# A change to a kernel

A Trainium2 kernel in Tile for eight cores. Each change is traced through the code before it is run; then its result is given, and at the end why.

## The inputs

From the reference program:

~~~python
kernel_name = 'mk_prb_d1_jaxref_r8_b4c78d'
~~~

The reference program's inputs, by name, type and shape, before any split over the cores:

~~~text
L0_attn_x: bfloat16 [1, 1024, 512]
L0_attn_in_proj_w: bfloat16 [18560, 512]
L0_attn_conv_w: bfloat16 [10240, 1, 4]
L0_attn_conv_b: bfloat16 [10240]
L0_attn_dt_bias: bfloat16 [128]
L0_attn_A_log: bfloat16 [128]
L0_attn_D: bfloat16 [128]
L0_attn_norm_w: bfloat16 [8192]
L0_attn_out_proj_w: bfloat16 [512, 8192]
L0_ffn_base_W: bfloat16 [512, 512]
L0_ffn_router_W: bfloat16 [8, 512]
L0_ffn_lora_A: bfloat16 [8, 512, 16]
L0_ffn_lora_B: bfloat16 [8, 16, 512]
~~~

## The kernel

This version passes the check below.

~~~python
from concourse import mybir
import concourse.bass as bass
from concourse.kernels.custom_comms.mesh import tile_mesh_einops_device, tile_mesh_allgather_device
BF = mybir.dt.bfloat16
F32 = mybir.dt.float32
AF = mybir.ActivationFunctionType
OP = mybir.AluOpType
AX = mybir.AxisListType
GRP = [list(range(8))]
EPS = 1e-5
NB, TB = 4, 256
NZ = 8
NBIG = 11
NWARM = 16
NQ = 4
def input_shard_spec():
    ax = ("core_a", "core_b", "hbm")
    return {
        "L0_attn_dt_bias": (ax,),
        "L0_attn_A_log": (ax,),
        "L0_attn_D": (ax,),
        "L0_attn_norm_w": (ax,),
        "L0_attn_out_proj_w": (None, ax),
        "L0_ffn_base_W": (ax, None),
        "L0_ffn_lora_B": (None, None, ax),
    }
def kernel(tc, ins, outs):
    nc = tc.nc
    out = outs[0]
    x = ins["L0_attn_x"]
    W = ins["L0_attn_in_proj_w"]
    pid = nc.sync.partition_id()
    pg = nc.gpsimd.partition_id()
    with (
        tc.sbuf_pool(name="cst", bufs=1) as cst,
        tc.sbuf_pool(name="wk", bufs=2) as wk,
        tc.psum_pool(name="pm", bufs=2) as pm,
        tc.psum_pool(name="pd", bufs=2) as pd,
        tc.tile_pool(name="dr", bufs=1, space=bass.MemoryType.DRAM) as dr,
    ):
        mmc = [0]
        def mmps(dtype=F32, n=512):
            mmc[0] += 1
            return pm.tile([128, n], dtype, tag=f"mm{mmc[0] % 2}", name="mm", bufs=1)
        def big():
            return wk.tile([128, 2590], BF, tag="big", name="big", bufs=NBIG)
        x_sb = cst.tile([128, NZ, 512], BF, name="x_sb")
        for q in range(4):
            nc.scalar.dma_start(out=x_sb[:, 2 * q:2 * q + 2, :], in_=x[0, 256 * q:256 * q + 256, :].rearrange("(q p) d -> p q d", p=128))
        WT = cst.tile([128, 4, 2304], BF, name="WT")
        WX = cst.tile([128, 4, 224], BF, name="WX")
        for a, n in ((0, 256), (256, 256), (512, 512)):
            nc.sync.dma_start_transpose(out=WT[:, :, a:a + n], in_=W[bass.ds(pid * 1024 + (8192 + a), n), :])
        nc.sync.dma_start_transpose(out=WT[:, :, 1024:1152], in_=W[bass.ds(pid * 128 + 16384, 128), :])
        nc.sync.dma_start_transpose(out=WT[:, :, 1152:1280], in_=W[bass.ds(pid * 128 + 17408, 128), :])
        nc.sync.dma_start_transpose(out=WX[:, :, 192:208], in_=W[bass.ds(pid * 16 + 18432, 16), :])
        nc.sync.dma_start_transpose(out=WX[:, :, 128:192], in_=ins["L0_ffn_base_W"][:, :])
        NST = 10 + 8
        stage = cst.tile([NST, 128], BF, name="stage")
        cb = ins["L0_attn_conv_b"]
        cw = ins["L0_attn_conv_w"]
        cwst = big()[0:10, 0:512].rearrange("p (c k) -> p c k", k=4)
        rst = big()[0:8, 0:512]
        Dst = cst.tile([8, 2], BF, name="Dst")
        alog = cst.tile([128, 16], BF, name="alog")
        dtb = cst.tile([128, 16], BF, name="dtb")
        lB = cst.tile([128, 64], BF, name="lB")
        xcol = cst.tile([128, NZ, 64], BF, name="xcol")
        def params_a():
            nc.gpsimd.dma_start(out=stage[0:8, :], in_=cb[bass.ds(pg * 1024, 1024)].rearrange("(a c) -> a c", c=128))
            nc.gpsimd.dma_start(out=stage[8:10, :], in_=cb[8192:10240].rearrange("(a g c) -> a g c", a=2, c=128)[:, bass.ds(pg, 1), :].rearrange("a g c -> a (g c)"))
            nc.gpsimd.dma_start(out=cwst[0:8, :, :], in_=cw[bass.ds(pg * 1024, 1024), 0, :].rearrange("(a c) k -> a c k", c=128))
            nc.gpsimd.dma_start(out=cwst[8:10, :, :], in_=cw[8192:10240, 0, :].rearrange("(a g c) k -> a g c k", a=2, c=128)[:, bass.ds(pg, 1), :, :].rearrange("a g c k -> a (g c) k"))
            nc.gpsimd.dma_start(out=rst, in_=ins["L0_ffn_router_W"][:, :])
        def params_l(k):
            nc.gpsimd.dma_start(
                out=WX[:, k, 0:128].rearrange("p (e r) -> p e r", e=8),
                in_=ins["L0_ffn_lora_A"][:, 128 * k:128 * k + 128, :].rearrange("e p r -> p e r"),
            )
        def params_b():
            nc.gpsimd.dma_start(out=dtb[:], in_=ins["L0_attn_dt_bias"][None, :].to_broadcast([128, 16]))
            nc.gpsimd.dma_start(out=alog[:], in_=ins["L0_attn_A_log"][None, :].to_broadcast([128, 16]))
            nc.gpsimd.dma_start(out=stage[10:18, :], in_=ins["L0_attn_norm_w"][:].rearrange("(a c) -> a c", c=128))
            nc.gpsimd.dma_start(out=Dst[:], in_=ins["L0_attn_D"][:].rearrange("(a c) -> a c", c=2))
            nc.gpsimd.dma_start(out=lB[:], in_=ins["L0_ffn_lora_B"][:, :, :].rearrange("e r c -> (e r) c"))
            nc.gpsimd.dma_start(out=xcol[:], in_=x[0, :, bass.ds(pg * 64, 64)].rearrange("(z p) c -> p z c", p=128))
        xnT = cst.tile([128, 4, NZ * 128], BF, name="xnT")
        def ln_alloc():
            return wk.tile([128, 2, 2], F32, name="mv", bufs=4), wk.tile([128, 2], F32, name="rs", bufs=4)
        def ln_half(q, j, m):
            st = wk.tile([128, 6], F32, name="st")
            nc.vector.bn_stats(out=st[:], in_=x_sb[:, 2 * q + j, :])
            nc.vector.bn_aggr(out=m[0][:, j, :], in_=st[:])
        def ln_fin(m):
            nc.vector.tensor_scalar(m[1][:], m[0][:, :, 1], EPS, None, op0=OP.add)
            nc.gpsimd.tensor_tensor(m[1][:], m[1][:], mhalf[:], op=OP.pow)
        def ln_stats(q):
            m = ln_alloc()
            ln_half(q, 0, m)
            ln_half(q, 1, m)
            ln_fin(m)
            return m
        def ln_norm(q, mv, rs):
            for j in range(2):
                t = 2 * q + j
                nc.vector.tensor_scalar(x_sb[:, t, :], x_sb[:, t, :], mv[:, j, 0:1], rs[:, j:j + 1], op0=OP.subtract, op1=OP.mult)
                pt_ = mmps(BF, 512)
                for k in range(4):
                    nc.tensor.transpose(out=pt_[:, 128 * k:128 * k + 128], in_=x_sb[:, t, 128 * k:128 * k + 128], identity=ident[:])
                nc.scalar.activation(xnT[:, :, 128 * t:128 * t + 128], pt_[:].rearrange("p (k t) -> p k t", k=4), AF.Copy)
        us = {}
        hsc = {}
        sg = {}
        xTs = {}
        BT = cst.tile([128, NB, 2, 128], BF, name="BT")
        GRPS = ((0, 4), (4, 4), (8, 2))
        def pair():
            return pd.tile([128, 4, TB], F32, tag="df", name="df")
        def u_start(b):
            u = big()[:].rearrange("p (c t) -> p c t", c=10)
            us[b] = u
            if b == 0:
                nc.vector.memset(u[:, :, 0:3], 0.0)
            else:
                nc.vector.tensor_copy(u[:, :, 0:3], us[b - 1][:, :, TB:TB + 3])
        def u_grp(b, gi):
            t0 = TB * b
            c0, n = GRPS[gi]
            ps = pair()
            for j in range(n):
                ct = c0 + j
                for k in range(4):
                    nc.tensor.matmul(ps[:, j, :], lhsT=WT[:, k, 128 * ct:128 * ct + 128], rhs=xnT[:, k, t0:t0 + TB], start=(k == 0), stop=(k == 3))
            if b < 1:
                nc.scalar.activation(us[b][:, c0:c0 + n, 3:3 + TB], ps[:, 0:n, :], AF.Copy)
            else:
                nc.vector.tensor_copy(us[b][:, c0:c0 + n, 3:3 + TB], ps[:, 0:n, :])
        def ph_u(b):
            if b:
                u_start(b)
            for gi in range(3):
                u_grp(b, gi)
        stks = {}
        def ph_stk(b):
            u = us[b]
            for i in range(4):
                st_ = big()
                sv = st_[:, 0:2560].rearrange("p (c t) -> p c t", c=10)
                stks[b, i] = sv
                for k in range(4):
                    eng = nc.sync if b < 1 or k < 2 or (b == 1 and i < 2) else nc.gpsimd
                    eng.dma_start(out=sv[32 * k:32 * k + 32, :, :], in_=u[32 * i:32 * i + 32, :, k:k + TB])
        cvc = [0]
        def cvps():
            cvc[0] += 1
            t_ = pm.tile([128, 512], F32, tag="y", name="cv") if cvc[0] % 2 else mmps()
            return t_[:].rearrange("p (c t) -> p c t", c=2)
        def conv_grp(b, gi):
            if gi == 4:
                hsc[b] = wk.tile([128, 10, TB], BF, name="hsc", bufs=4)
            h = hsc[b]
            c0, n = 2 * gi, 2
            ps = cvps()
            for j in range(n):
                ct = c0 + j
                for i in range(4):
                    nc.tensor.matmul(ps[32 * i:32 * i + 32, j, :], lhsT=CW[:, 4 * ct + i, :], rhs=stks[b, i][:, ct, :], start=True, stop=True, tile_position=(0, 32 * i))
            for j in range(n):
                ct = c0 + j
                nc.scalar.activation(h[:, ct, :], ps[:, j, :], AF.Silu, bias=par[:, ct:ct + 1])
        def ph_xT(b):
            h = hsc[b]
            nc.sync.dma_start_transpose(out=BT[:, b, :, :], in_=h[:, 8, :])
            xT = big()[:, 0:2048].rearrange("p (c t) -> p c t", c=16)
            xTs[b] = xT
            nc.sync.dma_start_transpose(out=xT, in_=h[:, 0:8, :].rearrange("p c t -> p (c t)"))
        CBs = {}
        def ph_cb(b):
            h = hsc[b]
            pc = mmps()
            for zz in range(2):
                cs = slice(128 * zz, 128 * zz + 128)
                nc.tensor.matmul(pc[:, cs], lhsT=h[:, 8, cs], rhs=h[:, 9, cs], start=True, stop=True)
            cb_ = wk.tile([128, 2, 128], BF, name="CBm", bufs=4)
            nc.vector.tensor_copy(cb_[:], pc[:, 0:256].rearrange("p (z s) -> p z s", z=2))
            for zz in range(2):
                CBs[2 * b + zz] = cb_[:, zz, :]
        xdts = {}
        xws = {}
        def ph_xw(z):
            xw = wk.tile([128, 16, 64], BF, name="xw", bufs=7)
            xws[z] = xw
            nc.gpsimd.tensor_tensor(xw[:], xdts[z][:], ex3[:, 0, z, :, None].to_broadcast([128, 16, 64]), op=OP.mult)
        def gate_t(b, qd):
            t0 = TB * b
            ps = cvps()
            for j in range(2):
                c0 = 1280 + 128 * (2 * qd + j)
                for k in range(4):
                    nc.tensor.matmul(ps[:, j, :], lhsT=WT[:, k, c0:c0 + 128], rhs=xnT[:, k, t0:t0 + TB], start=(k == 0), stop=(k == 3))
            th = wk.tile([128, 8, 2, 64], BF, tag="pt", name="th")[:].rearrange("p a b c -> p (a b c)").bitcast(F32).rearrange("p (a t) -> p a t", a=2)
            nc.scalar.activation(th, ps, AF.Tanh, scale=0.5)
            nc.vector.scalar_tensor_tensor(sg[b][:, 2 * qd:2 * qd + 2, :], th, 1.0, ps, op0=OP.add, op1=OP.mult)
        def ph_q(b, cts=(0, 1, 2, 3, 4, 5, 6, 7)):
            h = hsc[b]
            for ct in cts:
                if b == 3 and ct >= 4:
                    nc.vector.tensor_scalar(h[:, ct, :], h[:, ct, :], par[:, 18 + ct:19 + ct], 0.5, op0=OP.mult, op1=OP.mult)
                else:
                    nc.vector.tensor_scalar(h[:, ct, :], h[:, ct, :], par[:, 18 + ct:19 + ct], None, op0=OP.mult)
            hv = h[:, cts[0]:cts[-1] + 1, :]
            nc.vector.tensor_tensor(hv, hv, sg[b][:, cts[0]:cts[-1] + 1, :], op=OP.mult)
        def ph_xdt(b, zzs=(0, 1)):
            for zz in zzs:
                z = 2 * b + zz
                xv = xTs[b].rearrange("p (c z) q -> p c z q", z=2)[:, :, zz, :].rearrange("p c (e q) -> p c e q", e=2)
                xdt = wk.tile([128, 16, 64], BF, name="xdt", bufs=8)
                xdts[z] = xdt
                nc.vector.tensor_tensor(xdt[:].rearrange("p (c e) q -> p c e q", e=2), xv, dt[:, z, :].rearrange("p (c e) -> p c e", e=2)[:, :, :, None].to_broadcast([128, 8, 2, 64]), op=OP.mult)
        def gate_grp(b, gp):
            t0 = TB * b
            if gp == 0:
                sg[b] = wk.tile([128, 8, TB], BF, name="sg", bufs=4)
            ps = pair()
            for j in range(4):
                c0 = 1280 + 128 * (4 * gp + j)
                for k in range(4):
                    nc.tensor.matmul(ps[:, j, :], lhsT=WT[:, k, c0:c0 + 128], rhs=xnT[:, k, t0:t0 + TB], start=(k == 0), stop=(k == 3))
            nc.scalar.activation(sg[b][:, 4 * gp:4 * gp + 4, :], ps[:], AF.Silu)
        exs = cst.tile([128, NZ, 24], F32, name="exs")
        exb = cst.tile([128, NZ, 192], BF, name="exb")
        def extras(t):
            ps = mmps()
            for k in range(4):
                nc.tensor.matmul(ps[:, 0:216], lhsT=xnT[:, k, 128 * t:128 * t + 128], rhs=WX[:, k, 0:216], start=(k == 0), stop=(k == 3))
            nc.vector.tensor_copy(exs[:, t, :], ps[:, 192:216])
            nc.scalar.activation(exb[:, t, :], ps[:, 0:192], AF.Copy)
        WoS = x_sb
        def nc_wos():
            nc.sync.dma_start_transpose(out=WoS[:], in_=ins["L0_attn_out_proj_w"][:, :])
        with tc.manual_schedule():
            wz = big()
            nc.vector.memset(wz[:, 0:512], 0.0)
            u_start(0)
            ident = cst.tile([128, 128], BF, name="ident")
            nc.gpsimd.memset(ident[:], 1.0)
            nc.gpsimd.affine_select(out=ident[:], in_=ident[:], pattern=[[-1, 128]], compare_op=OP.is_equal, fill=0.0, base=0, channel_multiplier=1)
            mhalf = cst.tile([128, 2], F32, name="mhalf")
            nc.gpsimd.memset(mhalf[:], -0.5)
            pz = pm.tile([128, 512], F32, tag="y", name="pz")
            def warm(n):
                for _ in range(n):
                    nc.tensor.matmul(pz[:], lhsT=wz[:, 0:128], rhs=wz[:, 0:512], start=True, stop=True)
            warm(NWARM)
            params_a()
            dmod = cst.tile([128, 32], BF, name="dmod")
            for g in range(4):
                nc.vector.tensor_copy(dmod[32 * g:32 * g + 32, :], ident[32 * g:32 * g + 32, 32 * g:32 * g + 32])
            sel = big()[:, 0:512].rearrange("p (i k r) -> p i k r", i=4, k=4)
            nc.vector.tensor_copy(sel, ident[:].rearrange("p (i r) -> p i r", i=4)[:, :, None, :].to_broadcast([128, 4, 4, 32]))
            m0 = ln_stats(0)
            params_l(0)
            m1 = ln_alloc()
            ln_half(1, 0, m1)
            ln_norm(0, *m0)
            ln_half(1, 1, m1)
            ln_fin(m1)
            params_l(1)
            params_l(2)
            m2 = ln_stats(2)
            u_grp(0, 0)
            u_grp(0, 1)
            ln_norm(1, *m1)
            params_l(3)
            m3 = ln_stats(3)
            params_b()
            u_grp(0, 2)
            ph_stk(0)
            nc.sync.dma_start_transpose(out=WT[:, :, 1280:2304], in_=W[bass.ds(pid * 1024, 1024), :])
            ln_norm(2, *m2)
            ln_norm(3, *m3)
            tri = cst.tile([128, 128], F32, name="tri")
            nc.gpsimd.memset(tri[:], 1.0)
            nc.gpsimd.affine_select(out=tri[:], in_=tri[:], pattern=[[1, 128]], compare_op=OP.is_ge, fill=0.0, base=0, channel_multiplier=-1)
            trig = cst.tile([128, 128], F32, name="trig")
            nc.gpsimd.memset(trig[:], 1.0)
            nc.gpsimd.affine_select(out=trig[:], in_=trig[:], pattern=[[-1, 128]], compare_op=OP.is_gt, fill=0.0, base=0, channel_multiplier=1)
            ones32 = cst.tile([128, 128], F32, name="ones32")
            nc.gpsimd.memset(ones32[:], 1.0)
            ones1 = cst.tile([128, 1], BF, name="ones1")
            nc.gpsimd.memset(ones1[:], 1.0)
            pref = cst.tile([128, 8], F32, name="pref")
            for e in range(8):
                nc.gpsimd.memset(pref[:, e:e + 1], float(8 - e))
            pr = mmps(BF, 512)
            for k in range(4):
                nc.tensor.transpose(out=pr[:, 8 * k:8 * k + 8], in_=rst[:, 128 * k:128 * k + 128], identity=ident[:8, :8])
            nc.vector.tensor_copy(WX[:, :, 208:216], pr[:, 0:32].rearrange("p (k e) -> p k e", k=4))
            pp = mmps(BF, 1024)
            nc.tensor.transpose(out=pp[:, 0:NST], in_=stage[:], identity=ident[:NST, :NST])
            Dex = cst.tile([8, 2, 64], BF, name="Dex")
            nc.vector.tensor_copy(Dex[:], Dst[:, :, None].to_broadcast([8, 2, 64]))
            nc.tensor.transpose(out=pp[:, 18:26], in_=Dex[:].rearrange("p a b -> p (a b)"), identity=ident[:8, :8])
            for k in range(4):
                nc.tensor.transpose(out=pp[:, 32 + 10 * k:42 + 10 * k], in_=cwst[:, :, k], identity=ident[:10, :10])
            par = cst.tile([128, 26], F32, name="par")
            nc.vector.tensor_copy(par[:], pp[:, 0:26])
            cwc = cst.tile([128, 4, 10], BF, name="cwc")
            nc.vector.tensor_copy(cwc[:], pp[:, 32:72].rearrange("p (k c) -> p k c", k=4))
            pw = mmps()
            for i in range(4):
                nc.tensor.matmul(pw[:, 40 * i:40 * i + 40], lhsT=sel[:, i, :, :], rhs=cwc[:], start=True, stop=True)
            W4 = cst.tile([128, 10, 4], BF, name="W4")
            for k in range(4):
                s = slice(32 * k, 32 * k + 32)
                nc.vector.tensor_copy(W4[s, :, :].rearrange("p c i -> p i c"), pw[s, 0:160].rearrange("p (i k c) -> p i k c", i=4, k=4)[:, :, k, :])
            for t in range(NZ):
                extras(t)
            u_start(1)
            v = cst.tile([128, NZ, 16], F32, name="v")
            nc.vector.tensor_tensor(v[:], exs[:, :, 0:16], dtb[:, None, :].to_broadcast([128, NZ, 16]), op=OP.add)
            na = cst.tile([128, NZ, 16], F32, name="na")
            nc.vector.scalar_tensor_tensor(na[:], v[:], -1.0, v[:], op0=OP.mult, op1=OP.min)
            Aex = cst.tile([128, 16], F32, name="Aex")
            nc.scalar.activation(Aex[:], alog[:], AF.Exp)
            nc.scalar.activation(na[:], na[:], AF.Exp)
            nc.scalar.activation(na[:], na[:], AF.Ln, bias=1.0)
            u_grp(1, 0)
            CW = cst.tile([128, 40, 32], BF, name="CW")
            nc.vector.tensor_tensor(CW[:], W4[:].rearrange("p c i -> p (c i)")[:, :, None].to_broadcast([128, 40, 32]), dmod[:, None, :].to_broadcast([128, 40, 32]), op=OP.mult)
            u_grp(1, 1)
            u_grp(1, 2)
            nc_wos()
            La = cst.tile([128, 2, NZ, 128], BF, name="La")
            nc.gpsimd.memset(La[0:64], 0.0)
            nc.gpsimd.memset(La[64:128], 1.0)
            for lh in range(2):
                nc.gpsimd.affine_select(out=La[0:64, lh, 0, :], in_=La[0:64, lh, 0, :], pattern=[[-1, 128]], compare_op=OP.is_ge, fill=-3.0e38, base=64 * lh, channel_multiplier=1)
            nc.gpsimd.tensor_copy(La[0:64, :, 1:NZ, :], La[0:64, :, 0:1, :].to_broadcast([64, 2, NZ - 1, 128]))
            oh = cst.tile([128, 128], BF, name="oh")
            nc.gpsimd.tensor_copy(oh[0:64, 0:64], ident[0:64, 0:64])
            nc.gpsimd.tensor_copy(oh[0:64, 64:128], ident[0:64, 0:64])
            nc.gpsimd.memset(oh[64:128, :], -1.0)
            nc.gpsimd.affine_select(out=oh[64:128, 0:16], in_=oh[64:128, 0:16], pattern=[[-3, 16]], compare_op=OP.is_ge, fill=0.0, base=-3, channel_multiplier=1)
            nc.gpsimd.affine_select(out=oh[64:128, 0:16], in_=oh[64:128, 0:16], pattern=[[3, 16]], compare_op=OP.is_ge, fill=0.0, base=5, channel_multiplier=-1)
            Ras = []
            for i in range(2):
                Ra = cst.tile([128, 16, 128], BF, name=f"Ra{i}")
                nc.gpsimd.tensor_copy(Ra[0:64], oh[0:64, None, :].to_broadcast([64, 16, 128]))
                nc.gpsimd.tensor_copy(Ra[64:128], oh[64:128, 0:16, None].to_broadcast([64, 16, 128]))
                Ras.append(Ra)
            ph_stk(1)
            dt = cst.tile([128, NZ, 16], F32, name="dt")
            nc.vector.scalar_tensor_tensor(dt[:], v[:], 0.0, na[:], op0=OP.max, op1=OP.add)
            nc.vector.tensor_scalar(dt[:], dt[:], 100.0, None, op0=OP.min)
            Adt = cst.tile([128, NZ, 16], F32, name="Adt")
            nc.vector.scalar_tensor_tensor(Adt[:], dt[:], -1.0, Aex[:, None, :].to_broadcast([128, NZ, 16]), op0=OP.mult, op1=OP.mult)
            Adf = Adt[:].rearrange("p z h -> p (z h)")
            conv_grp(0, 4)
            conv_grp(0, 0)
            u_start(2)
            u_grp(2, 0)
            dgD = cst.tile([128, 8, 128], BF, name="dgD")
            for ct in range(8):
                nc.vector.tensor_scalar(dgD[:, ct, :], ident[:], par[:, 18 + ct:19 + ct], None, op0=OP.mult)
            conv_grp(0, 1)
            conv_grp(0, 2)
            u_grp(2, 1)
            conv_grp(0, 3)
            u_grp(2, 2)
            pa = mmps()
            nc.tensor.matmul(pa[:, 0:128], lhsT=Adf, rhs=tri[:], start=True, stop=True)
            nc.tensor.matmul(pa[:, 128:256], lhsT=trig[:], rhs=Adf, start=True, stop=True)
            nc.tensor.matmul(pa[:, 256:384], lhsT=ones32[:], rhs=Adf, start=True, stop=True)
            a32 = cst.tile([128, 128], F32, name="a32")
            acc = cst.tile([128, 256], F32, name="acc")
            nc.vector.tensor_copy(a32[:], pa[:, 0:128])
            nc.vector.tensor_copy(acc[:], pa[:, 128:384])
            P3 = cst.tile([128, 3, 128], BF, name="P3")
            r1 = cst.tile([128, 128], F32, name="r1")
            hi_of = lambda t_: t_[:].bitcast(BF).rearrange("p (l two) -> p l two", two=2)[:, :, 1]
            nc.vector.tensor_copy(P3[:, 0, :], hi_of(a32))
            nc.vector.tensor_tensor(r1[:], a32[:], P3[:, 0, :], op=OP.subtract)
            nc.vector.tensor_copy(P3[:, 1, :], hi_of(r1))
            nc.vector.tensor_tensor(P3[:, 2, :], r1[:], P3[:, 1, :], op=OP.subtract)
            ex3 = cst.tile([128, 2, NZ, 16], F32, name="ex3")
            nc.scalar.activation(ex3[:].rearrange("p a z h -> p (a z h)"), acc[:], AF.Exp)
            eA = cst.tile([128, 128], BF, name="eA")
            nc.scalar.activation(eA[:], a32[:], AF.Exp)
            u_start(3)
            for gi in range(3):
                u_grp(3, gi)
            dp = dr.tile([128, 3, 128], BF, name="dp")
            dpe = dr.tile([128, 128], BF, name="dpe")
            dpv = dp[:].rearrange("(z h) q l -> (h q) z l", z=NZ)
            dpw = dp[:].rearrange("(z h) q l -> z q h l", z=NZ)
            ph_stk(2)
            nc.sync.dma_start(out=dp[:], in_=P3[:])
            nc.sync.dma_start(out=dpe[:], in_=eA[:])
            def ra_load(z):
                nc.sync.dma_start(out=Ras[z % 2][64:67, :, :], in_=dpw[z])
            ph_cb(0)
            conv_grp(1, 4)
            conv_grp(1, 0)
            conv_grp(1, 1)
            gate_grp(0, 0)
            conv_grp(1, 2)
            conv_grp(1, 3)
            ph_xT(0)
            ph_stk(3)
            lg = exs[:, :, 16:24]
            shp = [128, NZ, 8]
            def rt(name, s=shp):
                return cst.tile(list(s), F32, name=name)
            m1 = rt("m1", (128, NZ)); m2 = rt("m2", (128, NZ)); km = rt("km", (128, NZ))
            key = rt("key"); s1 = rt("s1"); s2 = rt("s2"); l2 = rt("l2")
            e21 = rt("e21", (128, NZ)); w1 = rt("w1", (128, NZ)); w2 = rt("w2", (128, NZ))
            bc = lambda t_: t_[:, :, None].to_broadcast(shp)
            prb = pref[:, None, :].to_broadcast(shp)
            nc.vector.tensor_reduce(out=m1[:], in_=lg, axis=AX.X, op=OP.max)
            nc.vector.tensor_tensor(key[:], lg, bc(m1), op=OP.is_equal)
            nc.vector.tensor_tensor(key[:], key[:], prb, op=OP.mult)
            nc.vector.tensor_reduce(out=km[:], in_=key[:], axis=AX.X, op=OP.max)
            nc.vector.tensor_tensor(s1[:], key[:], bc(km), op=OP.is_equal)
            nc.vector.scalar_tensor_tensor(l2[:], s1[:], -3.0e38, lg, op0=OP.mult, op1=OP.add)
            nc.vector.tensor_reduce(out=m2[:], in_=l2[:], axis=AX.X, op=OP.max)
            nc.vector.tensor_tensor(e21[:], m2[:], m1[:], op=OP.subtract)
            nc.scalar.activation(e21[:], e21[:], AF.Tanh, scale=0.5)
            nc.vector.tensor_tensor(key[:], l2[:], bc(m2), op=OP.is_equal)
            nc.vector.tensor_tensor(key[:], key[:], prb, op=OP.mult)
            nc.vector.tensor_reduce(out=km[:], in_=key[:], axis=AX.X, op=OP.max)
            nc.vector.tensor_tensor(s2[:], key[:], bc(km), op=OP.is_equal)
            nc.vector.tensor_scalar(w1[:], e21[:], -1.0, 1.0, op0=OP.mult, op1=OP.add)
            nc.vector.tensor_scalar(w2[:], e21[:], 1.0, None, op0=OP.add)
            nc.vector.tensor_tensor(s1[:], s1[:], bc(w1), op=OP.mult)
            nc.vector.tensor_tensor(s2[:], s2[:], bc(w2), op=OP.mult)
            nc.vector.tensor_tensor(s1[:], s1[:], s2[:], op=OP.add)
            midw = wk.tile([128, NZ, 128], BF, tag="xdt", name="midw", bufs=8)
            for z in range(NZ):
                nc.gpsimd.tensor_tensor(midw[:, z, :].rearrange("p (e r) -> p e r", e=8), exb[:, z, 0:128].rearrange("p (e r) -> p e r", e=8), s1[:, z, :, None].to_broadcast([128, 8, 16]), op=OP.mult)
            for ct in range(8):
                nc.vector.tensor_scalar(WoS[:, ct, :], WoS[:, ct, :], par[:, 10 + ct:11 + ct], None, op0=OP.mult)
            gate_grp(0, 1)
            ph_cb(1)
            for lh in range(2):
                nc.sync.dma_start(out=La[67:115, lh, :, :], in_=dpv)
            for z in range(2):
                ra_load(z)
            ph_xT(1)
            ph_xdt(0)
            ph_xw(0)
            ph_xw(1)
            conv_grp(2, 4)
            conv_grp(2, 0)
            gate_grp(1, 0)
            conv_grp(2, 1)
            conv_grp(2, 2)
            conv_grp(2, 3)
            ph_cb(2)
            ph_xT(2)
            ph_q(0)
            gate_grp(1, 1)
            pt_ = mmps(BF, 1024)
            for z in range(NZ):
                nc.tensor.transpose(out=pt_[:, 128 * z:128 * z + 128], in_=midw[:, z, :], identity=ident[:])
            midT = wk.tile([128, 1024], BF, tag="xdt", name="midT", bufs=8)
            nc.vector.tensor_copy(midT[:, 0:1024], pt_[:])
            gate_grp(2, 0)
            pi = mmps()
            for z in range(NZ):
                nc.tensor.matmul(pi[:, 64 * z:64 * z + 64], lhsT=midT[:, 128 * z:128 * z + 128], rhs=lB[:], start=True, stop=True)
            ffx = cst.tile([128, NZ, 64], F32, name="ffx")
            nc.vector.tensor_tensor(ffx[:], pi[:].rearrange("p (z c) -> p z c", z=NZ), exb[:, :, 128:192], op=OP.add)
            nc.gpsimd.tensor_tensor(ffx[:], ffx[:], xcol[:], op=OP.add)
            ph_xdt(1)
            ph_xw(2)
            ph_xw(3)
            conv_grp(3, 4)
            conv_grp(3, 0)
            gate_grp(2, 1)
            conv_grp(3, 1)
            conv_grp(3, 2)
            conv_grp(3, 3)
            gate_grp(3, 0)
            ph_q(1)
            ph_cb(3)
            ph_xT(3)
            WTf = WT[:].rearrange("p k c -> p (k c)")
            Es = {}
            Ms = {}
            Css = {}
            pts = {}
            rgs = {}
            ys = {}
            g2s = {}
            st8 = {"S": None, "Sd": None}
            def eab(z):
                return WTf[:, 2048 * (z % 2):2048 * (z % 2) + 2048]
            def eab_load(z):
                nc.sync.dma_start(out=eab(z), in_=dpe[16 * z:16 * z + 16, :].rearrange("h l -> (h l)")[None, :].to_broadcast([128, 2048]))
            def exps(z, hgs=(0, 1)):
                if 0 in hgs:
                    E = big()
                    Es[z] = E[:, 0:2048].rearrange("p (h l) -> p h l", h=16)
                Ev = Es[z]
                Ra = Ras[z % 2]
                for hg in hgs:
                    df = pair()
                    dv = df[:].rearrange("p (a b) t -> p a (b t)", a=2)
                    for lh in range(2):
                        nc.tensor.matmul(dv[:, lh, :], lhsT=La[0:115, lh, z, :], rhs=Ra[0:115, 8 * hg:8 * hg + 8, 64 * lh:64 * lh + 64], start=True, stop=True)
                    nc.scalar.activation(Ev[:, 8 * hg:8 * hg + 8, :].rearrange("p h (a l) -> p a h l", a=2), dv.rearrange("p a (h l) -> p a h l", h=8), AF.Exp)
                if 1 in hgs and z + 2 < NZ:
                    ra_load(z + 2)
            def mk(z, part):
                b, zz = divmod(z, 2)
                if part == 0:
                    M = big()
                    Mv = M[:, 0:2048].rearrange("p (h l) -> p h l", h=16)
                    Ms[z] = Mv
                    nc.vector.tensor_tensor(Mv, Es[z], CBs[z][:, None, :].to_broadcast([128, 16, 128]), op=OP.mult)
                elif z > 0:
                    Cs = WTf[:, 4096 + 2048 * (z % 2):6144 + 2048 * (z % 2)].rearrange("p (h l) -> p h l", h=16)
                    Css[z] = Cs
                    ev = eab(z).rearrange("p (h l) -> p h l", h=16)
                    cv = hsc[b][:, 9, 128 * zz:128 * zz + 128][:, None, :].to_broadcast([128, 16, 128])
                    n = 8 if z <= NQ else 16
                    nc.vector.tensor_tensor(Cs[:, 0:n, :], ev[:, 0:n, :], cv[:, 0:n, :], op=OP.mult)
            def mkp(z):
                if 0 < z <= NQ:
                    b, zz = divmod(z, 2)
                    Cs = WTf[:, 4096 + 2048 * (z % 2):6144 + 2048 * (z % 2)].rearrange("p (h l) -> p h l", h=16)
                    ev = eab(z).rearrange("p (h l) -> p h l", h=16)
                    cv = hsc[b][:, 9, 128 * zz:128 * zz + 128][:, None, :].to_broadcast([128, 8, 128])
                    nc.gpsimd.tensor_tensor(Cs[:, 8:16, :], ev[:, 8:16, :], cv, op=OP.mult)
            pyz = {}
            def ymm(z):
                b, zz = divmod(z, 2)
                cs = slice(128 * zz, 128 * zz + 128)
                h = hsc[b]
                pys = [pm.tile([128, 4, 128], F32, tag="y", name="py") for _ in range(2)]
                pyz[z] = pys
                dg = z >= NQ
                if dg:
                    for ct in range(8):
                        nc.tensor.matmul(pys[ct // 4][:, ct % 4, :], lhsT=dgD[:, ct, :], rhs=h[:, ct, cs], start=(ct % 4 == 0), stop=False, skip_group_check=True)
                for ct in range(8):
                    py = pys[ct // 4]
                    for e in range(2):
                        hd = 2 * ct + e
                        nc.tensor.matmul(py[64 * e:64 * e + 64, ct % 4, :], lhsT=xdts[z][:, hd, :], rhs=Ms[z][:, hd, :], start=(not dg and ct % 4 == 0), stop=(z == 0 and ct % 4 == 3), tile_position=(0, 64 * e), skip_group_check=True)
                if z > 0:
                    S = Ss[z - 1]
                    for ct in range(8):
                        py = pys[ct // 4]
                        for e in range(2):
                            hd = 2 * ct + e
                            nc.tensor.matmul(py[64 * e:64 * e + 64, ct % 4, :], lhsT=S[:, hd, :], rhs=Css[z][:, hd, :], start=False, stop=(ct % 4 == 3), tile_position=(0, 64 * e), skip_group_check=True)
            def gated(z):
                b, zz = divmod(z, 2)
                cs = slice(128 * zz, 128 * zz + 128)
                y = xnT[:, z % 2, :].rearrange("p (c t) -> p c t", c=8)
                ys[z] = y
                for hf in range(2):
                    yh, gh = y[:, 4 * hf:4 * hf + 4, :], sg[b][:, 4 * hf:4 * hf + 4, cs]
                    if b == 3 and hf == 1:
                        nc.vector.scalar_tensor_tensor(yh, pyz[z][hf][:], 0.5, gh, op0=OP.mult, op1=OP.mult)
                    else:
                        nc.vector.tensor_tensor(yh, pyz[z][hf][:], gh, op=OP.mult)
                if z < NQ:
                    nc.vector.tensor_tensor(y, y, hsc[b][:, 0:8, cs], op=OP.add)
                g2 = xnT[:, 2 + z % 2, :].rearrange("p (c t) -> p c t", c=8)
                g2s[z] = g2
                nc.scalar.activation(g2, y, AF.Square)
            Ss = {}
            Sds = {}
            def states(z):
                b, zz = divmod(z, 2)
                Sn = wk.tile([128, 16, 64], BF, name="S")
                for hf in range(2):
                    pst = mmps()
                    nc.tensor.matmul(pst[:], lhsT=BT[:, b, zz, :], rhs=xws[z][:, 8 * hf:8 * hf + 8, :], start=True, stop=True)
                    o = Sn[:, 8 * hf:8 * hf + 8, :]
                    pv = pst[:].rearrange("p (h q) -> p h q", h=8)
                    if z == 0:
                        nc.vector.tensor_copy(o, pv)
                    else:
                        nc.vector.tensor_tensor(o, pv, Sds[z - 1][:, 8 * hf:8 * hf + 8, :], op=OP.add)
                Ss[z] = Sn
            def sdec(z):
                Sd = WTf[:, 8192:9216].rearrange("p (h q) -> p h q", h=16)
                nc.gpsimd.tensor_tensor(Sd, Ss[z][:], ex3[:, 1, z + 1, :, None].to_broadcast([128, 16, 64]), op=OP.mult)
                Sds[z] = Sd
            def stat(z):
                b, zz = divmod(z, 2)
                pq = mmps()
                for ct in range(8):
                    nc.tensor.matmul(pq[:, 0:1], lhsT=g2s[z][:, ct, :], rhs=ones1[:], start=(ct == 0), stop=(ct == 7))
                rg = wk.tile([128, 1], F32, name="rg")
                nc.vector.tensor_scalar(rg[:], pq[:, 0:1], 1.0 / 1024, EPS, op0=OP.mult, op1=OP.add)
                nc.gpsimd.tensor_tensor(rg[:], rg[:], mhalf[:, 0:1], op=OP.pow)
                rgs[z] = rg
            def po_mm(z, po, cts):
                for ct in cts:
                    nc.tensor.matmul(po, lhsT=ys[z][:, ct, :], rhs=WoS[:, ct, :], start=(ct == 0), stop=(ct == 7))
            def po_out(z, po):
                b, zz = divmod(z, 2)
                if zz == 0:
                    pts[b] = wk.tile([128, 8, 2, 64], BF, name="pt")
                nc.scalar.activation(pts[b][:, :, zz, :], po.rearrange("p (s f) -> p s f", s=8), AF.Copy, scale=rgs[z][:, 0:1])
            def outp(z):
                po = mmps()[:]
                po_mm(z, po, range(8))
                po_out(z, po)
            rsds = {}
            def reduce(b):
                rsd = wk.tile([128, 128], BF, name="rsd")
                rsds[b] = rsd
                tile_mesh_einops_device(tc, rsd[:], pts[b][:].rearrange("p s z f -> p (s z f)"), reduce="R p (S f) -> S p f", op=OP.add, replica_groups=GRP)
            def gather(b):
                fin = wk.tile([128, 2, 64], BF, name="fin")
                nc.vector.tensor_tensor(fin[:], rsds[b][:].rearrange("p (z f) -> p z f", z=2), ffx[:, 2 * b:2 * b + 2, :], op=OP.add)
                og = wk.tile([128, 2, 512], BF, name="og", bufs=1)
                tile_mesh_allgather_device(tc, og[:], fin[:], "R p z f -> S p z (R f)", replica_groups=GRP)
                nc.sync.dma_start(out=out[0, TB * b:TB * b + TB, :].rearrange("(z p) d -> p z d", p=128), in_=og[:])
            exps(0)
            gate_t(3, 2)
            gate_t(3, 3)
            mk(0, 0)
            eab_load(1)
            exps(1)
            eab_load(2)
            for z in range(NZ):
                if z < NZ - 1:
                    states(z)
                if z + 1 < NZ:
                    mkp(z + 1)
                if z == 0:
                    exps(2)
                ymm(z)
                if z > 0:
                    stat(z - 1)
                if z + 1 < NZ - 1:
                    sdec(z)
                gated(z)
                if z > 0:
                    outp(z - 1)
                if z + 1 < NZ:
                    mk(z + 1, 0)
                    mk(z + 1, 1)
                if z >= 4 and z % 2 == 0:
                    gather(z // 2 - 2)
                if z >= 3 and z % 2 == 1:
                    reduce(z // 2 - 1)
                if z + 3 < NZ:
                    eab_load(z + 3)
                    exps(z + 3)
                if z < 4:
                    ph_xdt(2 + z // 2, (z % 2,))
                if 1 <= z <= 3:
                    ph_xw(z + 3)
            po = pair()[:, 0:2, :].rearrange("p a t -> p (a t)")
            po_mm(NZ - 1, po, range(4))
            stat(NZ - 1)
            po_mm(NZ - 1, po, range(4, 8))
            gather(2)
            po_out(NZ - 1, po)
            reduce(3)
            gather(3)
~~~

## The check

Each version is built for the chip and then run in the instruction-level simulator with its race detector on. The run must end, and the outputs must be finite and agree with the reference within bounds. A version can fail by a data race, a semaphore race, a deadlock, NaN or inf, wrong values, a read of memory that it has not written, or a refusal by the build. The simulator fills memory that was never written with NaN and refuses most reads of bytes that still belong to an earlier tile. Tile gives a tile its slot at its first write; tiles of one tag take their slots in the order in which the code first writes them, while other ready work may be reordered; a deadlock over slots is found when the kernel is built. The race detector takes semaphore waits and drains, with what follows from them, as order. Queue order serves between TensorE's matmuls and transposes, except in the row-tile case below; on another engine it does not order a compute instruction's write after an earlier compute instruction's read, whatever the distance. It also counts as data races, when nothing orders them, two engines on one PSUM bank and 32-partition quadrant, reads included; two matmuls from different row tiles of one tiling mode into one bank and quadrant; and two Pool instructions in which different Q7 cores both read or both write the same 16 partitions, the cores being counted from each operand's start partition. A wait on an engine's compute instruction covers its earlier compute instructions. Most reads of SBUF or PSUM bytes last written under another tensor's name are refused, padding included.

## Change 1, to the kernel above

~~~diff
--- before.py
+++ after.py
@@ -12,7 +12,7 @@
 NZ = 8
 NBIG = 11
 NWARM = 16
-NQ = 4
+NQ = 6
 def input_shard_spec():
     ax = ("core_a", "core_b", "hbm")
     return {
@@ -148,7 +148,7 @@
                 sv = st_[:, 0:2560].rearrange("p (c t) -> p c t", c=10)
                 stks[b, i] = sv
                 for k in range(4):
-                    eng = nc.sync if b < 1 or k < 2 or (b == 1 and i < 2) else nc.gpsimd
+                    eng = nc.sync if k < (4, 2, 2, 1)[b] or (b == 1 and i < 2) else nc.gpsimd
                     eng.dma_start(out=sv[32 * k:32 * k + 32, :, :], in_=u[32 * i:32 * i + 32, :, k:k + TB])
         cvc = [0]
         def cvps():
@@ -442,49 +442,51 @@
                 nc.vector.tensor_scalar(WoS[:, ct, :], WoS[:, ct, :], par[:, 10 + ct:11 + ct], None, op0=OP.mult)
             gate_grp(0, 1)
             ph_cb(1)
+            ph_xT(1)
             for lh in range(2):
                 nc.sync.dma_start(out=La[67:115, lh, :, :], in_=dpv)
             for z in range(2):
                 ra_load(z)
-            ph_xT(1)
             ph_xdt(0)
             ph_xw(0)
             ph_xw(1)
+            gate_grp(1, 0)
             conv_grp(2, 4)
             conv_grp(2, 0)
-            gate_grp(1, 0)
             conv_grp(2, 1)
+            gate_grp(1, 1)
             conv_grp(2, 2)
             conv_grp(2, 3)
             ph_cb(2)
             ph_xT(2)
-            ph_q(0)
-            gate_grp(1, 1)
+            ph_xdt(1)
+            ph_xw(2)
             pt_ = mmps(BF, 1024)
             for z in range(NZ):
                 nc.tensor.transpose(out=pt_[:, 128 * z:128 * z + 128], in_=midw[:, z, :], identity=ident[:])
             midT = wk.tile([128, 1024], BF, tag="xdt", name="midT", bufs=8)
             nc.vector.tensor_copy(midT[:, 0:1024], pt_[:])
             gate_grp(2, 0)
+            ph_q(0)
+            conv_grp(3, 4)
+            conv_grp(3, 0)
+            conv_grp(3, 1)
             pi = mmps()
             for z in range(NZ):
                 nc.tensor.matmul(pi[:, 64 * z:64 * z + 64], lhsT=midT[:, 128 * z:128 * z + 128], rhs=lB[:], start=True, stop=True)
             ffx = cst.tile([128, NZ, 64], F32, name="ffx")
             nc.vector.tensor_tensor(ffx[:], pi[:].rearrange("p (z c) -> p z c", z=NZ), exb[:, :, 128:192], op=OP.add)
             nc.gpsimd.tensor_tensor(ffx[:], ffx[:], xcol[:], op=OP.add)
-            ph_xdt(1)
-            ph_xw(2)
-            ph_xw(3)
-            conv_grp(3, 4)
-            conv_grp(3, 0)
-            gate_grp(2, 1)
-            conv_grp(3, 1)
             conv_grp(3, 2)
             conv_grp(3, 3)
-            gate_grp(3, 0)
-            ph_q(1)
+            ph_xw(3)
             ph_cb(3)
             ph_xT(3)
+            ph_xdt(2)
+            gate_grp(2, 1)
+            ph_q(1)
+            gate_grp(3, 0)
+            ph_q(2, (0, 1, 2, 3))
             WTf = WT[:].rearrange("p k c -> p (k c)")
             Es = {}
             Ms = {}
@@ -524,15 +526,15 @@
                     Css[z] = Cs
                     ev = eab(z).rearrange("p (h l) -> p h l", h=16)
                     cv = hsc[b][:, 9, 128 * zz:128 * zz + 128][:, None, :].to_broadcast([128, 16, 128])
-                    n = 8 if z <= NQ else 16
+                    n = 12 if z < NQ else 16
                     nc.vector.tensor_tensor(Cs[:, 0:n, :], ev[:, 0:n, :], cv[:, 0:n, :], op=OP.mult)
             def mkp(z):
-                if 0 < z <= NQ:
+                if 0 < z < NQ:
                     b, zz = divmod(z, 2)
                     Cs = WTf[:, 4096 + 2048 * (z % 2):6144 + 2048 * (z % 2)].rearrange("p (h l) -> p h l", h=16)
                     ev = eab(z).rearrange("p (h l) -> p h l", h=16)
-                    cv = hsc[b][:, 9, 128 * zz:128 * zz + 128][:, None, :].to_broadcast([128, 8, 128])
-                    nc.gpsimd.tensor_tensor(Cs[:, 8:16, :], ev[:, 8:16, :], cv, op=OP.mult)
+                    cv = hsc[b][:, 9, 128 * zz:128 * zz + 128][:, None, :].to_broadcast([128, 4, 128])
+                    nc.gpsimd.tensor_tensor(Cs[:, 12:16, :], ev[:, 12:16, :], cv, op=OP.mult)
             pyz = {}
             def ymm(z):
                 b, zz = divmod(z, 2)
@@ -620,7 +622,7 @@
             def gather(b):
                 fin = wk.tile([128, 2, 64], BF, name="fin")
                 nc.vector.tensor_tensor(fin[:], rsds[b][:].rearrange("p (z f) -> p z f", z=2), ffx[:, 2 * b:2 * b + 2, :], op=OP.add)
-                og = wk.tile([128, 2, 512], BF, name="og", bufs=1)
+                og = wk.tile([128, 2, 512], BF, name="og")
                 tile_mesh_allgather_device(tc, og[:], fin[:], "R p z f -> S p z (R f)", replica_groups=GRP)
                 nc.sync.dma_start(out=out[0, TB * b:TB * b + TB, :].rearrange("(z p) d -> p z d", p=128), in_=og[:])
             exps(0)
@@ -635,6 +637,10 @@
                     states(z)
                 if z + 1 < NZ:
                     mkp(z + 1)
+                if z >= 4 and z % 2 == 0:
+                    gather(z // 2 - 2)
+                if z >= 3 and z % 2 == 1:
+                    reduce(z // 2 - 1)
                 if z == 0:
                     exps(2)
                 ymm(z)
@@ -648,16 +654,14 @@
                 if z + 1 < NZ:
                     mk(z + 1, 0)
                     mk(z + 1, 1)
-                if z >= 4 and z % 2 == 0:
-                    gather(z // 2 - 2)
-                if z >= 3 and z % 2 == 1:
-                    reduce(z // 2 - 1)
                 if z + 3 < NZ:
                     eab_load(z + 3)
                     exps(z + 3)
-                if z < 4:
-                    ph_xdt(2 + z // 2, (z % 2,))
-                if 1 <= z <= 3:
+                if z == 0:
+                    ph_q(2, (4, 5, 6, 7))
+                if z in (1, 3):
+                    ph_xdt(3, (z // 2,))
+                if z in (1, 2, 3):
                     ph_xw(z + 3)
             po = pair()[:, 0:2, :].rearrange("p a t -> p (a t)")
             po_mm(NZ - 1, po, range(4))
~~~

### Trace

1. The hunks in order.
 - `NQ = 6`: the `dg` branch of `ymm`, the add in `gated`, and the split in `mk`/`mkp`.
 - `ph_stk`: queue choice by `(4, 2, 2, 1)[b]`.
 - Middle block: `ph_xT(1)` moves ahead of the `La` loads. The `gate_grp`, `conv_grp`, `ph_xdt`, `ph_xw` and `ph_q` calls are reordered, with `ph_xdt(2)` and half of `ph_q(2)` placed before the loop. Tags touched: `xdt`, `big`, `xw`, `sg`, `hsc`, `mm0`/`mm1`, `y`, `df`.
 - `mk`/`mkp`: split 12/4 instead of 8/8.
 - `og`: `bufs=1` is dropped, so the default of `wk` (2) applies.
 - Loop: `gather`/`reduce` move before `ymm`; the tail calls become `ph_q(2, (4..7))` at z=0, `ph_xdt(3, ..)` at z=1 and 3, and `ph_xw(z+3)` at z=1, 2, 3.

2. `NQ`: does the D term occur exactly once per z? `dg = z >= NQ` adds `dgD` times raw h for z=6, 7 only. `if z < NQ` adds `hsc[b]` for z=0..5, so h of b=0, 1, 2 must hold h·D·gate. `ph_q(0)`, `ph_q(1)`, `ph_q(2, (0..3))` and `ph_q(2, (4..7))` supply that, and b=3 gets no `ph_q`. The first z using b=2 is 4, long after z=0. The term occurs once for every z.

3. Is h overwritten before its raw readers? `ph_xT(2)` reads `h[:, 0:8]` ahead of both halves of `ph_q(2)`; `ph_cb` reads only rows 8 and 9. `ph_q(0)` and `ph_q(1)` also follow their transposes. The gate rows exist: `gate_grp(2, 0)` and `gate_grp(2, 1)` both precede the first half of `ph_q(2)`, and `gate_grp(1, 1)` precedes `ph_q(1)`. Nothing is read too early.

4. PSUM flags for z=4, 5, now without `dg`: `start=(not dg and ct % 4 == 0)` is true for e=0 on partitions 0–63 and e=1 on 64–127. The Trainium skill's PSUM page gives the zero region as bank × written quadrants, so neither start clears the other's bits. Later column blocks find clear bits and overwrite, then the `S` products add. This is the form of z=1..3 applied to two more z.

5. `Cs` coverage: for z=1..5 `mk` writes heads 0:12 and `mkp` 12:16, with `cv` broadcast to `[128, 4, 128]`. For z=6, 7 n=16 and `mkp` is skipped. All 16 heads are written once in each trip, and `eab(z+1)` is consumed in trip z before `eab_load(z+3)` reuses its half.

6. `ph_stk`: b=0 all sync; b=1 k<2 or i<2 on sync; b=2 k<2; b=3 only k=0. The sole alteration is k=1 of b=3 going to the Pool queue. It is a plain copy, with no transpose or cast, and legal there.

7. `xdt` tag, 8 slots, first writes in order: midw, z0, z1, z2, z3, midT, z4, z5, then z6 (trip 1) and z7 (trip 3). The ninth needs one release; midw was last read by the transposes ahead of `midT`. The tenth has `midT` free after `pi`, and z0 free after `ymm(0)`. No cycle appears.

8. `xw`: 7 slots for z0..z6. `ph_xw(4)` and `(5)` use tiles from `ph_xdt(2)`; `ph_xw(6)` in trip 3 uses `xdts[6]` from trip 1. `states(6)` comes in trip 6. Every name is set before use.

9. `big`, 11 slots: the order xT0, stk3 ×4, xT1, xT2, xT3, E0, M0, E1 is unchanged. xT2 is released earlier, by `ph_xdt(2)` before the loop. xT3 is held until trip 3. At `mk(4, 0)` the live set is about xT3, E4, E5 and the new M, leaving room. Pressure does not grow.

10. PSUM rotation: each `mmps`/`cvps`/`pair` tile in the reordered block is filled and evacuated before its tag comes round in the code: `pt_` is copied into `midT`, `pi` is read by `ffx`, and the conv tiles by the Silu. The moved `reduce`/`gather` take no PSUM in the printed lines.

11. Moved collectives: trip 3 `reduce(0)` needs pts[0], written by `outp(0)` in trip 1 and `outp(1)` in trip 2. Trip 5 needs `outp(3)` of trip 4, and trip 7 needs `outp(5)` of trip 6. `gather(0)` in trip 4 and `gather(1)` in trip 6 follow their reduces. The inner lines of the two helpers are not printed.

12. `og` grows by 2·512·2 = 2048 B per partition. Does the space hold? `cst` in bytes:
 - x_sb 8192, WT 18432, xnT 8192, Ra0+Ra1 8192, La 4096, exb 3072, CW 2560, BT+dgD+ffx 6144: 58880.
 - WX 1792; xcol, acc, ex3 3072; exs, P3 1536: 65280.
 - Nine of 512 (tri, trig, ones32, v, na, dt, Adt, a32, r1) 4608; nine of 256 (stage, ident, Dex, oh, eA, key, s1, s2, l2) 2304: 72192.
 - Small tiles padded to 32 B: Dst, alog, dtb, mhalf, ones1, pref 192; lB 128; dmod, Aex 128; par 128; cwc, W4 192; six [128, 8] F32 tiles 192: 960. Total 73152.

13. `wk`: big 11·5184 = 57024; mv, rs, st 320; hsc 20480; CBm 2048; xw 14336; pt 4096; xdt 16384; sg 16384; S 4096; rg 64; rsd 512; fin 512. Sum 136256. With one `og` 138304, with two 140352.

14. Totals: before, 73152 + 138304 = 211456. After, 213504. The Trainium skill's SBUF page gives 224 KiB active less 16 KiB of DMA-descriptor scratch, about 208 KiB, which is 212992 B. The old total leaves 1536 B; the new one is 512 B over.

15. Could padding decide it? Without 32 B rounding, big loses 44 B, the small `wk` tiles 232 and the small `cst` tiles 138, in all 414: 213090, still 98 over. Could tags share space? Every `cst` tile has its own name with one slot, and the shared tags `pt`, `xdt` and `big` are already counted once. No tile is removed or shrunk by the diff. Any staging inside the mesh helpers would only add.

16. Weighing: order, values, slots and collectives close. The one certain fault is space: two `og` slots bring SBUF to 213504 B against about 212992 B, which is met at build time, before anything runs. The remaining doubt is the exact usable limit, given as approximate. The forecast is a refusal by the build for lack of SBUF.

Verdict before the run: the build refuses it (chance of passing: 14 in 100).

### Result

The version was refused by the build.

~~~text
ValueError: Not enough space for pool "wk" with 137.0625 kb per partition, max_allocated=0 in MemoryType.SB. There was 136.40625 kb per partition left
Pool allocated at kernel.py:41
~~~

## Trying a fix

Steps 12 to 14 found this. Step 13's 140352 B for `wk` is the message's 137.0625 kb; 136.40625 kb, or 139680 B, was left, so 672 B are missing. Restoring `bufs=1` on `og` frees 2048 B and leaves the reordering whole.

~~~diff
--- before.py
+++ after.py
@@ -623,5 +623,5 @@
                 fin = wk.tile([128, 2, 64], BF, name="fin")
                 nc.vector.tensor_tensor(fin[:], rsds[b][:].rearrange("p (z f) -> p z f", z=2), ffx[:, 2 * b:2 * b + 2, :], op=OP.add)
-                og = wk.tile([128, 2, 512], BF, name="og")
+                og = wk.tile([128, 2, 512], BF, name="og", bufs=1)
                 tile_mesh_allgather_device(tc, og[:], fin[:], "R p z f -> S p z (R f)", replica_groups=GRP)
                 nc.sync.dma_start(out=out[0, TB * b:TB * b + TB, :].rearrange("(z p) d -> p z d", p=128), in_=og[:])
~~~

The pool shrinks to 138304 B, 135.0625 kb, and fits with 1376 B to spare. With one slot, each `og` waits for the previous output DMA, as in the passing kernel, and the order of `reduce` and `gather` calls is unchanged. The reordered tags were traced without a cycle. What remains is a fault that the early refusal hid, perhaps in the moved collectives, whose inner lines are not printed. A pass is likely. Chance of passing: 88 in 100.

The patched version passed the check.

The run confirms that the pool now fits and that the reordered kernel passes the check; it was not run on a chip. The patch cures the fault by taking back one line. It gives up the second `og` slot, so the overlap of one gather's output with the next. Giving `og` the tag `xdt` with its `bufs=8`, as `midw` and `midT` have it, whose slots are also 2048 B, would be another place to mend; no run tried it.

## Why change 1 failed

The deciding rule is that each tag reserves its slot count times its tile size, and the pool must fit whole in what the pools before it leave. The code gives the pool's size; the message gives the limit. Before the change, the explicit `bufs=1` overrode the default of 2 in `tc.sbuf_pool(name="wk", bufs=2)` and kept the pool inside that limit.

On a chip. The build refuses this version, so no program exists and nothing reaches a chip.

The trace in hindsight. The forecast was right. Step 13 decided it: its sum with two `og` slots is the message's figure to the byte.

Step 14 is false in two derived figures. "512 B over" should be 672, and "leaves 1536 B" should be 1376. It took the limit as 212992 B, while 73152 plus the 139680 B left is 212832 B, 160 B less; what holds those 160 B is not printed. Step 15's "still 98 over" inherits that limit; on the same unpadded sum it is 258.

The doubt about the exact limit is settled towards refusal. No second fault showed: the patched version passed with the rest of the change in place, which agrees with the verdict of step 16 that order, values, slots and collectives close. Its run had one `og` slot. Step 11 left the mesh helpers' unseen lines open.

To carry over. When a tag's slot count or tile size grows, as when a tile loses an explicit `bufs=1` and falls back to a larger pool default, add up the whole pool in bytes against the space left. In a nearly full SBUF one extra 2048 B slot is enough for a refusal.
